# Rebalancing the last batch's tail: second-layernorm statistics for its first tile, and the SiLU/gating step of its first half

A Trainium2 kernel in raw Bass, reviewed for correctness before it was run.

## The reference

~~~python
import numpy as np
import jax
import jax.numpy as jnp
def _softmax(x, axis=-1):
    return jax.nn.softmax(x, axis=axis)
def _gelu(x):
    return jax.nn.gelu(x, approximate=True)
def _silu(x):
    return jax.nn.silu(x)
def _sigmoid(x):
    return jax.nn.sigmoid(x)
def _layernorm(x, axis=-1, eps=1e-05):
    m = jnp.mean(x, axis=axis, keepdims=True)
    v = jnp.var(x, axis=axis, keepdims=True)
    return (x - m) / jnp.sqrt(v + eps)
def _scatter_add(tgt, idx, src, axis=0):
    return tgt.at[idx].add(src)
def _segment_sum(src, seg, n):
    return jax.ops.segment_sum(src, seg, n)
kernel_name = 'mk_seq_postln_d1_jaxref_r4_98ecc4'
def setup_inputs(seed: int=0):
    np.random.seed(seed)
    _w = jnp.asarray
    def _L0_attn_setup():
        import jax, jax.numpy as jnp
        import numpy as np
        B, T, H = (4, 512, 512)
        def _wkv(time_decay, time_first, k, v):
            td = -jnp.exp(time_decay.astype(jnp.float32))
            tf = time_first.astype(jnp.float32)
            kT = jnp.swapaxes(k, 0, 1).astype(jnp.float32)
            vT = jnp.swapaxes(v, 0, 1).astype(jnp.float32)
            bd = (k.shape[0], k.shape[2])
            init = (jnp.zeros(bd, jnp.float32), jnp.zeros(bd, jnp.float32), jnp.full(bd, -1e+38, jnp.float32))
            def step(carry, kv_t):
                num, den, mx = carry
                kt, vt = kv_t
                mfo = jnp.maximum(mx, kt + tf)
                e1 = jnp.exp(mx - mfo)
                e2 = jnp.exp(kt + tf - mfo)
                out = (e1 * num + e2 * vt) / (e1 * den + e2)
                mfs = jnp.maximum(mx + td, kt)
                e1s = jnp.exp(mx + td - mfs)
                e2s = jnp.exp(kt - mfs)
                return ((e1s * num + e2s * vt, e1s * den + e2s, mfs), out)
            _, outT = jax.lax.scan(step, init, (kT, vT))
            return jnp.swapaxes(outT, 0, 1).astype(k.dtype)
        key = jax.random.key(seed)
        ks = jax.random.split(key, 10)
        s = 0.02
        return {'hidden': jax.random.normal(ks[0], (B, T, H), jnp.float32), 'time_decay': jax.random.normal(ks[1], (H,), jnp.float32), 'time_first': jax.random.normal(ks[2], (H,), jnp.float32), 'time_mix_key': jax.random.uniform(ks[3], (1, 1, H), jnp.float32), 'time_mix_value': jax.random.uniform(ks[4], (1, 1, H), jnp.float32), 'time_mix_receptance': jax.random.uniform(ks[5], (1, 1, H), jnp.float32), 'Wk': jax.random.normal(ks[6], (H, H), jnp.float32) * s, 'Wv': jax.random.normal(ks[7], (H, H), jnp.float32) * s, 'Wr': jax.random.normal(ks[8], (H, H), jnp.float32) * s, 'Wo': jax.random.normal(ks[9], (H, H), jnp.float32) * s}
    _L0_attn_in = _L0_attn_setup()
    def _L0_ffn_setup():
        import jax, jax.numpy as jnp
        import numpy as np
        H = 512
        E = 8
        K = 2
        I = 16
        key = jax.random.key(seed)
        k1, k2, k3, k4 = jax.random.split(key, 4)
        B, T = (2, 1024)
        x = jax.random.normal(k1, (B, T, H), dtype=jnp.float32)
        router_w = jax.random.normal(k2, (E, H), dtype=jnp.float32) / np.sqrt(H)
        down_w = jax.random.normal(k3, (E, I, H), dtype=jnp.float32) / np.sqrt(H)
        up_w = jax.random.normal(k4, (E, H, I), dtype=jnp.float32) / np.sqrt(I)
        return {'x': x, 'router_w': router_w, 'down_w': down_w, 'up_w': up_w}
    _L0_ffn_in = _L0_ffn_setup()
    _d = {'L0_attn_hidden': _L0_attn_in['hidden'], 'L0_attn_time_decay': _L0_attn_in['time_decay'], 'L0_attn_time_first': _L0_attn_in['time_first'], 'L0_attn_time_mix_key': _L0_attn_in['time_mix_key'], 'L0_attn_time_mix_value': _L0_attn_in['time_mix_value'], 'L0_attn_time_mix_receptance': _L0_attn_in['time_mix_receptance'], 'L0_attn_Wk': _L0_attn_in['Wk'], 'L0_attn_Wv': _L0_attn_in['Wv'], 'L0_attn_Wr': _L0_attn_in['Wr'], 'L0_attn_Wo': _L0_attn_in['Wo'], 'L0_ffn_router_w': _L0_ffn_in['router_w'], 'L0_ffn_down_w': _L0_ffn_in['down_w'], 'L0_ffn_up_w': _L0_ffn_in['up_w']}
    _x0 = _d['L0_attn_hidden']
    _d['L0_attn_hidden'] = jax.random.normal(jax.random.fold_in(jax.random.key(seed), 1), (8, 512, 512), dtype=_x0.dtype)
    del _x0
    return _d
def reference(L0_attn_hidden, L0_attn_time_decay, L0_attn_time_first, L0_attn_time_mix_key, L0_attn_time_mix_value, L0_attn_time_mix_receptance, L0_attn_Wk, L0_attn_Wv, L0_attn_Wr, L0_attn_Wo, L0_ffn_router_w, L0_ffn_down_w, L0_ffn_up_w):
    def _L0_attn_ref(hidden, time_decay, time_first, time_mix_key, time_mix_value, time_mix_receptance, Wk, Wv, Wr, Wo):
        import jax, jax.numpy as jnp
        import numpy as np
        B, T, H = (4, 512, 512)
        def _wkv(time_decay, time_first, k, v):
            td = -jnp.exp(time_decay.astype(jnp.float32))
            tf = time_first.astype(jnp.float32)
            kT = jnp.swapaxes(k, 0, 1).astype(jnp.float32)
            vT = jnp.swapaxes(v, 0, 1).astype(jnp.float32)
            bd = (k.shape[0], k.shape[2])
            init = (jnp.zeros(bd, jnp.float32), jnp.zeros(bd, jnp.float32), jnp.full(bd, -1e+38, jnp.float32))
            def step(carry, kv_t):
                num, den, mx = carry
                kt, vt = kv_t
                mfo = jnp.maximum(mx, kt + tf)
                e1 = jnp.exp(mx - mfo)
                e2 = jnp.exp(kt + tf - mfo)
                out = (e1 * num + e2 * vt) / (e1 * den + e2)
                mfs = jnp.maximum(mx + td, kt)
                e1s = jnp.exp(mx + td - mfs)
                e2s = jnp.exp(kt - mfs)
                return ((e1s * num + e2s * vt, e1s * den + e2s, mfs), out)
            _, outT = jax.lax.scan(step, init, (kT, vT))
            return jnp.swapaxes(outT, 0, 1).astype(k.dtype)
        shifted = jnp.pad(hidden, ((0, 0), (1, 0), (0, 0)))[:, :-1]
        key = hidden * time_mix_key + shifted * (1.0 - time_mix_key)
        value = hidden * time_mix_value + shifted * (1.0 - time_mix_value)
        rec = hidden * time_mix_receptance + shifted * (1.0 - time_mix_receptance)
        k = key @ Wk
        v = value @ Wv
        r = jax.nn.sigmoid(rec @ Wr)
        rwkv = _wkv(time_decay, time_first, k, v)
        return r * rwkv @ Wo
    def _L0_ffn_ref(x, router_w, down_w, up_w):
        import jax, jax.numpy as jnp
        import numpy as np
        H = 512
        E = 8
        K = 2
        I = 16
        logits = jnp.einsum('bth,eh->bte', x, router_w)
        weights = jax.nn.softmax(logits, axis=-1)
        top_w, top_idx = jax.lax.top_k(weights, K)
        topk_mask = jnp.sum(jax.nn.one_hot(top_idx, E, dtype=x.dtype), axis=-2)
        gate = weights * topk_mask
        h = jnp.einsum('bth,eih->beti', x, down_w)
        a = jax.nn.silu(h)
        expert_out = jnp.einsum('beti,ehi->beth', a, up_w)
        out = jnp.einsum('beth,bte->bth', expert_out, gate)
        return out
    x = L0_attn_hidden
    x = _layernorm(x + _L0_attn_ref(x, L0_attn_time_decay, L0_attn_time_first, L0_attn_time_mix_key, L0_attn_time_mix_value, L0_attn_time_mix_receptance, L0_attn_Wk, L0_attn_Wv, L0_attn_Wr, L0_attn_Wo), axis=-1)
    x = _layernorm(x + _L0_ffn_ref(x, L0_ffn_router_w, L0_ffn_down_w, L0_ffn_up_w), axis=-1)
    return x
_drawn_inputs = setup_inputs
def setup_inputs(seed=0):
    import zlib
    import numpy as np
    out = dict(_drawn_inputs(seed))
    spreads = {}
    factors = {'L0_attn_time_mix_key': 4.851,
     'L0_attn_time_mix_receptance': 5.471,
     'L0_attn_Wk': 3.529,
     'L0_attn_Wr': 3.493,
     'L0_attn_time_first': 3.13}
    for name, (base, spread) in spreads.items():
        noise = np.random.default_rng([zlib.crc32(name.encode()), seed]).standard_normal(out[name].shape)
        drawn = base * np.exp(spread * noise) if base else spread * noise
        out[name] = jnp.asarray(drawn.astype(out[name].dtype))
    for name, factor in factors.items():
        out[name] = (out[name] * factor).astype(out[name].dtype)
    return out
~~~

## The kernel before

This version passed the check below.

Parts that the change does not touch are left out, as marked.

~~~python
import math
from contextlib import ExitStack
import concourse.bass as bass
from concourse import mybir
F32 = mybir.dt.float32
F32R = mybir.dt.float32r
ALU = mybir.AluOpType
ACT = mybir.ActivationFunctionType
AX = mybir.AxisListType
NB, T, H = 8, 512, 512
C = H // 128
NT = T // 128
E, I = 8, 16
EI = E * I
HD = EI + E
U = NB * C
LAST = NB - 1
NEG = -1e38
EPS = 1e-5
NKT = 2 * C
NRW = 7
CLIP = 22.0
E_CLIP = math.exp(-CLIP)
TABLES = "natural_log_exp_and_others"
def rwkv_moe_postln(nc, x, xt, vec, wk, wv, wr, wo, dr, up, tri, out):
    with ExitStack() as ctx:
        def sb(name, shape, dt=F32):
            return ctx.enter_context(nc.sbuf_tensor(name, shape, dt))
        def bank(name):
            return ctx.enter_context(nc.psum_tensor(name, [128, 512], F32))
        def sem(name):
            return ctx.enter_context(nc.semaphore(name))
        WKH, WKL = sb("WKH", [128, C, H], F32R), sb("WKL", [128, C, H], F32R)
        WVH, WVL = sb("WVH", [128, C, H], F32R), sb("WVL", [128, C, H], F32R)
        WRH, WRL = sb("WRH", [128, C, H], F32R), sb("WRL", [128, C, H], F32R)
        WOH, WOL = sb("WOH", [128, C, H], F32R), sb("WOL", [128, C, H], F32R)
        DR = sb("DR", [128, C, HD])
        IDN = sb("IDN", [128, 128])
        TRI = sb("TRI", [128, E * E])
        VEC = sb("VEC", [128, 5, C])
        CST = sb("CST", [128, 7, C])
        sb("GAP0", [128, 48])
        XT = sb("XT", [128, C, T + 1])
        XN = [sb(f"XN{i}", [128, NT, H]) for i in range(2)]
        D = sb("D", [128, C, T])
        KT = sb("KT", [128, NKT, T])
        KH, KL = sb("KH", [128, C, T], F32R), sb("KL", [128, C, T], F32R)
        VH, VL = sb("VH", [128, C, T], F32R), sb("VL", [128, C, T], F32R)
        RH, RL = sb("RH", [128, C, T], F32R), sb("RL", [128, C, T], F32R)
        M = sb("M", [128, T + 1])
        sb("GAP1", [128, 8])
        EX = sb("EX", [128, 2, T])
        NUM, DEN = sb("NUM", [128, T + 1]), sb("DEN", [128, T + 1])
        NU, DQ = sb("NU", [128, T]), sb("DQ", [128, T])
        JUNK = sb("JUNK", [128, T])
        RW = sb("RW", [128, NRW, T])
        TH, TL = sb("TH", [128, C, 128], F32R), sb("TL", [128, C, 128], F32R)
        HS = [sb(f"HS{i}", [128, NT, HD]) for i in range(2)]
        GS = sb("GS", [128, 3, NT * E])
        GM = sb("GM", [128, 3, NT])
        SUM1, SQ1, LV1, RS1, NM1 = (sb(n + "1", [128, 3 * NT]) for n in ("SUM", "SQ", "LV", "RS", "NM"))
        ST, MV = sb("ST", [128, 7, 6]), sb("MV", [128, 7, 2])
        SQ2, LV2, RS2 = (sb(n + "2", [128, 3 * NT]) for n in ("SQ", "LV", "RS"))
        SUMU, NMU, ZERO = sb("SUMU", [128, 1]), sb("NMU", [128, 1]), sb("ZERO", [128, 1])
        sb("GAP2", [128, 8])
        with ExitStack() as shared:
            X1T, _, AGT, UP = (shared.enter_context(nc.sbuf_tensor(n, d, F32)) for n, d in
                               (("X1T", [128, C, T]), ("GAP3", [128, 16]), ("AGT", [128, T]), ("UP", [128, H])))
        AGL, AGH, _ = sb("AGL", [128, T], F32R), sb("AGH", [128, T], F32R), sb("X1U", [128, 2, T])
        sb("GAP4", [128, 16])
        UPH, UPL = sb("UPH", [128, H], F32R), sb("UPL", [128, H], F32R)
        PK = [bank("PK0"), bank("PK1")]
        PV, PR = bank("PV"), bank("PR")
        PP, PH, PT, PU = bank("PP"), bank("PH"), bank("PT"), bank("PU")
        UPT = KT[:, 1, :]
        TD, NTD, CC, QB = (CST[:, i, :] for i in range(4))
        KEPT = CST[:, 4:7, :]
        def full(b, which, c):
            if b == 0:
                flat = [h[:, :, :].rearrange("p n h -> p (n h)")[:, 0:T] for h in (DR, *HS)]
                return ((RW[:, 2, :], flat[0], JUNK[:, :], KT[:, NKT - 1, :]), [RW[:, 3 + i, :] for i in range(C)],
                        (AGT[:, :], UP[:, :], flat[1], flat[2]))[which][c]
            if which == 2:
                return D[:, c, :]
            return KT[:, (C * (2 * (b - 1) + which) + c) % NKT, :]
        def xn_at(t):
            b, n = divmod(t, NT)
            return XT[:, n, 1:T + 1] if b == LAST else XN[b % 2][:, n, :]
        def col(t):
            b, n = divmod(t, NT)
            i = NT * (2 if b == LAST else b % 2) + n
            return slice(i, i + 1)
        STEPS = [(b, 0, NT) for b in range(LAST)] + [(LAST, 0, NT // 2), (LAST, NT // 2, NT)]
        spare = EX[:, :, :].rearrange("p a t -> p (a t)")
        def step_of(t):
            b, n = divmod(t, NT)
            return b + (b == LAST and n >= NT // 2)
        class Part:
            def __init__(self, k):
                self.b, lo, hi = STEPS[k]
                self.tiles, self.n = range(NT * self.b + lo, NT * self.b + hi), hi - lo
                tail = self.b == LAST
                hs = spare[:, 0:NT * HD].rearrange("p (n h) -> p n h", n=NT) if tail else HS[self.b % 2]
                gs = spare[:, 640:736].rearrange("p (i e) -> p i e", i=3) if tail else GS
                gm = spare[:, 768:780].rearrange("p (i n) -> p i n", i=3) if tail else GM
                own = KT[:, 2:4, :] if k == LAST - 1 else X1T
                s1, s2, pairs = (M, DEN, NUM) if tail else (own[:, 0, :], own[:, 1, :], own[:, 1, :])
                self.s1, self.s2 = (a[:, EI * lo:EI * hi] for a in (s1, s2))
                self.gt, self.eq = (pairs[:, o + E * E * lo:o + E * E * hi] for o in (0, 256))
                self.hs = hs[:, lo:hi, :]
                self.gs = [gs[:, i, E * lo:E * hi] for i in range(3)]
                self.gm = [gm[:, i, lo:hi] for i in range(3)]
                self.agt = (DQ if tail else NU if k == LAST - 1 else AGH)[:, 128 * lo:128 * hi]
                self.turned_at = ((PK[0], PH)[lo // 2] if tail else PT if k == LAST - 1 else PU)[:, 0:128 * (hi - lo)]
            def tiled(self, a):
                return a.rearrange("p (n h) -> p n h", n=self.n)
        PARTS = [Part(k) for k in range(len(STEPS))]
        def tail_bank(t, *banks):
            return banks[t % NT][:, :]
        def projected_at(t):
            if t // NT == LAST:
                return tail_bank(t, PP, PT, PK[0], PH)
            return (PU if t // NT == LAST - 1 and t % 2 else PP)[:, :]
        def turned_at(t):
            return tail_bank(t, PK[1], PV, PK[1], PV) if t // NT == LAST else PT[:, :]
        def x1t_at(t):
            b, n = divmod(t, NT)
            if b == LAST:
                return D[:, :, 128 * n:128 * n + 128]
            if b == 0:
                return AGT[:, :].rearrange("p (c t) -> p c t", c=C)
            return X1T[:, 2 + t % 2, :].rearrange("p (c t) -> p c t", c=C)
        def hidden_at(t):
            return ((PR, PP)[t % 2] if t // NT == LAST else PH)[:, 0:HD]
        def up_at(t):
            if t // NT == LAST:
                return tail_bank(t, PT, PK[0], PK[1], PV)
            if t // NT == LAST - 1:
                return tail_bank(t, PV, PR, PP, PU)
            return tail_bank(t, PU, PK[0], PH, PU) if t // NT == LAST - 2 else PU[:, :]
        MEASURED = [NT * (LAST - 2) + 1, NT * LAST + 1, NT * LAST + 2, NT * LAST + 3]
        MEASURED1 = [NT * LAST + 1, NT * LAST + 3]
        FINISHED = [NT * LAST + 2, NT * LAST + 3]
        def normalised(t):
            return t + 1 - sum(m <= t for m in FINISHED)
        def squared(t, measured):
            return t + 1 - sum(m <= t for m in measured)
        def hs_at(t):
            p = PARTS[step_of(t)]
            return p.hs[:, t - p.tiles[0], :]
        FIRST, SPLIT = NT, NT * LAST
        ODD = 3 * C
        def by_pool(n):
            return n - (n >= ODD)
        def rw_at(u):
            b, c = divmod(u, C)
            return 2 * (C - 1) - c if b % 2 else c
        def half_at(b, c):
            return C - 1 - c if b % 2 else c
        def first_mix(which, c):
            return c + 1 + C * which if which == 2 else c + 1 + 2 * which + 2 * (c >= 2)
        def halved(t):
            return min(t, SPLIT) - FIRST
        def sems(names):
            return {n: sem("s_" + n) for n in names.split()}
        q = sems("vec ws00 ws01 ws02 ws10 ws11 ws12 ws20 ws21 ws22 wo dr up tri out0 out1 out2 out3 xt0 xt1 xt2 xt3 xn0 xn1 xn2 xn3 xm0 xm1 xm2 xm3 "
                 "rh rl7 woh wol wol1 th tl cm idn etd td cc hw lwk lwv lwr z0 om y "
                 "d kt hi lo k v r kc vc rc m w rl eb ea eq den p num bb c e rr t g ln f rw "
                 "wo_ res st1 mv1 sq1 lv1 rs1 nm1 nrp tr x1t h hc gx gm gd gr gs gw gt ge gq ga gk gg "
                 "sa se sl sg sh agd agt agc up_ res2 st2 mv2 sq2 lv2 rs2 nrm2 fin fina upx upm upc uph upl upt utc agl rl1")
        block = ctx.enter_context(nc.Block())
        SLOTS = range(U)
        def tiles_of(s):
            if s < C:
                return []
            if s < C * LAST:
                return [s - C]
            return list(range(NT * (LAST - 1), NT * LAST))[2 * (s - C * LAST):2 * (s - C * LAST) + 2]
        def batch(b):
            return 0 <= b < NB
        def gated(s):
            if s == U - 1:
                return LAST - 1
            return s // C - 2 if s % C == 1 and batch(s // C - 2) else None
        @block.sync
        def _(eng):
            def load_xt(b, c):
                if b:
                    eng.wait_ge(q["kt"], 3 * C * (b - 1) + 2 * C + c + 1)
                eng.dma_start(XT[:, c, 1:T + 1], xt[b, 128 * c:128 * c + 128, :]).then_inc(q[f"xt{c}"], 16)
            def load_xn(b, n):
                if b == LAST:
                    eng.wait_ge(q["kt"], 3 * C * NB)
                    eng.dma_start(XT[:, n, 1:T + 1], x[b, 128 * n:128 * n + 128, :]).then_inc(q[f"xt{n}"], 16)
                    return
                if b >= 2:
                    eng.wait_ge(q[f"out{n}"], 16 * (b - 1))
                eng.dma_start(XN[b % 2][:, n, :], x[b, 128 * n:128 * n + 128, :])\
                   .then_inc(q[f"x{'nm'[b % 2]}{n}"], 16)
            def store(b, n):
                if NT * b + n == FINISHED[0]:
                    eng.wait_ge(q["fin"], 1)
                else:
                    eng.wait_ge(q["nrm2"], normalised(NT * b + n))
                eng.dma_start(out[b, 128 * n:128 * n + 128, :], xn_at(NT * b + n)).then_inc(q[f"out{n}"], 16)
            def load_w(dst, src, s, lo=0, hi=H):
                eng.dma_start(dst[:, :, lo:hi], src.rearrange("(c p) n -> p c n", p=128)[:, :, lo:hi])\
                   .then_inc(q[s], 16)
            eng.dma_start(VEC[:, :, :], vec).then_inc(q["vec"], 16)
# ... lines 210 to 257 left out
            for n in range(NT):
                eng.wait_ge(q[f"out{n}"], 16 * NB)
        @block.tensor
        def _(eng):
# ... lines 262 to 513 left out
            ffn_up(t6 + 3)
            for t in range(t7, NT * NB):
                ffn_up(t)
        @block.scalar
        def _(eng):
# ... lines 519 to 560 left out
            def spread(t):
# ... lines 562 to 572 left out
                act("rs1", RS1[:, col(t)], LV1[:, col(t)], ACT.Exp, scale=-0.5)
            def spread2(t, n=1):
                cols = slice(col(t).start, col(t).start + n)
                if t in MEASURED:
                    i = MEASURED.index(t)
                    eng.wait_ge(q["mv2"], i + n)
                    eng.activation(LV2[:, cols], MV[:, i:i + n, 1], ACT.Ln, bias=EPS).then_inc(q["lv2"], n)
                else:
                    for u in range(t, t + n):
                        eng.wait_ge(q["res2"], u + 1)
                        act("sq2", JUNK[:, :] if u == t else KT[:, 0, :], xn_at(u), ACT.Square, accum_out=SQ2[:, col(u)])
                    eng.wait_ge(q["sq2"], squared(t + n - 1, MEASURED))
                    eng.activation(LV2[:, cols], SQ2[:, cols], ACT.Ln, bias=EPS, scale=1.0 / H).then_inc(q["lv2"], n)
                eng.wait_ge(q["lv2"], t + n)
# ... lines 587 to 590 left out
            def root2(t, n):
                cols = slice(col(t).start, col(t).start + n)
                eng.wait_ge(q["sq2"], squared(t + n - 1, MEASURED))
                eng.activation(LV2[:, cols], SQ2[:, cols], ACT.Ln, bias=EPS, scale=1.0 / H).then_inc(q["lv2"], n)
                eng.wait_ge(q["lv2"], t + n)
# ... lines 596 to 674 left out
            for s in SLOTS:
# ... lines 676 to 683 left out
                if j == 0 and batch(b - 3):
                    spread2(t3 + 2)
                if j == 3 and s < U - 1 and batch(b - 2):
                    spread2(t2)
                if j == 2 and batch(b + 1):
                    highs(b + 1, 0)
# ... lines 690 to 719 left out
                    highs(b + 1, 2, range(1, C - 1))
                for t in past[1:]:
                    turned(t)
                if s < U - 1:
                    decay_exps(s + 1)
                if s == 0:
                    high_weights(2)
                if j == 3 and b and batch(b + 1):
                    highs(b + 1, 2, range(C - 1, C))
                for t in now[:1] if j == 3 and b < LAST else []:
                    halve(t + 1)
                for t in past[:1]:
                    hidden_copy(t)
                if j == 3 and s < U - 1 and batch(b - 2):
                    spread2(t2 + 1)
                for t in now[:1]:
                    spread(t)
                for t in now[:1] if j < 3 and 1 < b < LAST else []:
                    halve(t + 1)
                if j == 2 and batch(b + 1):
                    highs(b + 1, 1, range(2))
                if s == C:
                    eng.wait_ge(q["wo"], 16)
                    act("woh", WOH[:, :, :], X1T[:, :, :], ACT.Copy)
                if j == 0 and batch(b - 3):
                    spread2(t3 + 3)
                if s == 3:
                    highs(1, 2, range(2, C))
                if s == 2 * C:
                    eng.wait_ge(q["up"], 16)
                    act("upx", JUNK[:, :], UP[:, :], ACT.Copy, accum_out=SUMU[:, :])
                if s == 2 * C + 1:
                    eng.wait_ge(q["upc"], 1)
                    eng.wait_ge(q["h"], NT)
                    act("uph", UPH[:, :], UP[:, :], ACT.Copy)
                for t in past[1:] if s < U - 2 else []:
                    hidden_copy(t)
                if s == U - 2:
                    last_highs(0, 1)
                    ffn_out(b - 2)
            t5, t6, t7 = (NT * (LAST - i) for i in (2, 1, 0))
            last_highs(3)
            ffn_in(LAST - 1)
            spread(t7)
            spread(t7 + 1)
            spread(t7 + 2)
            turned(t7)
            spread(t7 + 3)
            turned(t7 + 1)
            hidden_copy(t7)
            square2(t5, JUNK[:, :])
            turned(t7 + 2)
            hidden_copy(t7 + 1)
            turned(t7 + 3)
            ffn_in(LAST)
            hidden_copy(t7 + 2)
            hidden_copy(t7 + 3)
            ffn_out(LAST - 1)
            ffn_in(LAST + 1)
            root2(t5, 1)
            spread2(t5 + 1)
            square2(t5 + 2, JUNK[:, :])
            ffn_out(LAST)
            ffn_out(LAST + 1)
            square2(t5 + 3, KT[:, 0, :])
            root2(t5 + 2, 2)
            spread2(t6, 2)
            spread2(t6 + 2, 2)
            spread2(t7)
            spread2(t7 + 1, 3)
            eng.wait_ge(q["rs2"], NT * NB)
            act("fina", xn_at(t7 + 3), xn_at(t7 + 3), ACT.Copy, scale=RS2[:, col(t7 + 3)])
            eng.wait_ge(q["fina"], 1)
            eng.dma_start(out[LAST, 128 * 3:128 * 4, :], xn_at(t7 + 3)).then_inc(q["out3"], 16)
        @block.vector
        def _(eng):
            def scan_max(u):
                j = u % C
                eng.wait_ge(q["k"], u + 1)
                eng.wait_ge(q["w"], u)
                eng.tensor_tensor_scan(M[:, 1:T + 1], TD[:, j:j + 1].to_broadcast([128, T]), PK[u % 2][:, :], NEG,
                                       ALU.add, ALU.max).then_inc(q["m"], 1)
            def lead(u):
                j, pk = u % C, PK[u % 2]
                eng.wait_ge(q["m"], u + 1)
                eng.scalar_tensor_tensor(out=pk[:, :], in0=pk[:, :], scalar=NTD[:, j:j + 1],
                                         in1=M[:, 0:T], op0=ALU.add, op1=ALU.subtract).then_inc(q["w"], 1)
            def scan_den(u):
                eng.wait_ge(q["eb"], u + 1)
                eng.wait_ge(q["ea"], u + 1)
                eng.wait_ge(q["e"], u)
                eng.tensor_tensor_scan(DEN[:, 1:T + 1], PK[u % 2][:, :], EX[:, 0, :], 0.0, ALU.mult, ALU.add)\
                   .then_inc(q["den"], 1)
            def value_kept(u):
                b = EX[:, 0, :]
                eng.wait_ge(q["v"], u + 1)
                eng.wait_ge(q["den"], u + 1)
                eng.tensor_tensor(b, b, PV[:, :], ALU.mult).then_inc(q["p"], 1)
            def value_now(u):
                eng.wait_ge(q["eq"], u + 1)
                eng.wait_ge(q["p"], u + 1)
                eng.tensor_tensor(PV[:, :], EX[:, 1, :], PV[:, :], ALU.mult).then_inc(q["bb"], 1)
            def scan_num(u):
                eng.wait_ge(q["p"], u + 1)
                eng.wait_ge(q["c"], u)
                eng.tensor_tensor_scan(NUM[:, 1:T + 1], PK[u % 2][:, :], EX[:, 0, :], 0.0, ALU.mult, ALU.add)\
                   .then_inc(q["num"], 1)
            def numerator(u):
                eng.wait_ge(q["num"], u + 1)
                eng.wait_ge(q["bb"], u + 1)
                eng.wait_ge(q["rw"], u)
                eng.tensor_tensor(NU[:, :], NUM[:, 0:T], PV[:, :], ALU.add).then_inc(q["c"], 1)
            def gate(u):
                eng.wait_ge(q["e"], u + 1)
                eng.wait_ge(q["t"], u + 1)
                eng.scalar_tensor_tensor(out=PR[:, :], in0=PR[:, :], scalar=E_CLIP, in1=DQ[:, :],
                                         op0=ALU.add, op1=ALU.mult).then_inc(q["g"], 1)
            def weigh(u):
                eng.wait_ge(q["f"], u + 1)
                eng.wait_ge(q["c"], u + 1)
                if u >= NRW:
                    over = NT * ((u - NRW) // C + 1)
                    if FIRST < over <= SPLIT:
                        eng.wait_ge(q["tl"], halved(over))
                    else:
                        eng.wait_ge(q["wo_"], over)
                eng.tensor_tensor(RW[:, rw_at(u), :], NU[:, :], PR[:, :], ALU.mult).then_inc(q["rw"], 1)
            def mix(b, which, c):
                eng.wait_ge(q["d"], C * (b - 1) + c + 1)
                if which < 2:
                    i = C * (2 * (b - 1) + which) + c
                    if i >= NKT:
                        eng.wait_ge(q["lo"], by_pool(C * (3 * ((i - NKT) // (2 * C))) + (i - NKT) % (2 * C) + 1))
                if b == 1 and C * which + c == NKT - 1:
                    eng.wait_ge(q["k"], C)
                eng.scalar_tensor_tensor(out=full(b, which, c), in0=D[:, c, :], scalar=VEC[:, 2 + which, c:c + 1],
                                         in1=XT[:, c, 0:T], op0=ALU.mult, op1=ALU.add).then_inc(q["kt"], 1)
            def first_mixes(which, *chunks):
# ... lines 858 to 865 left out
            def residual(t):
                b, n = divmod(t, NT)
                if b == LAST:
                    eng.wait_ge(q[f"xt{n}"], 16 * (NB + 1))
                else:
                    eng.wait_ge(q[f"x{'nm'[b % 2]}{n}"], 16 * (b // 2 + 1))
# ... lines 872 to 883 left out
            def finish(t):
                eng.wait_ge(q["rs2"], t + 1)
                eng.tensor_scalar(xn_at(t), xn_at(t), RS2[:, col(t)], None, ALU.mult).then_inc(q["fin"], 1)
            def moments2(t):
                i = MEASURED.index(t)
                eng.wait_ge(q["res2"], t + 1)
                eng.bn_stats(ST[:, i, :], xn_at(t)).then_inc(q["st2"], 1)
# ... lines 891 to 935 left out
            def gated_low(k):
                eng.wait_ge(q["agc"], k + 1)
                eng.tensor_tensor(AGL[:, :], PARTS[k].turned_at, AGH[:, :].bitcast(F32), ALU.subtract)\
                   .then_inc(q["agl"], 1)
            def silu_of(k):
                p = PARTS[k]
                eng.wait_ge(q["sg"], k + 1)
                eng.tensor_tensor(p.tiled(p.s1), p.tiled(p.s1), p.hs[:, :, 0:EI], ALU.mult).then_inc(q["sh"], 1)
            def silu_gated(k):
                p = PARTS[k]
                eng.wait_ge(q["sh"], k + 1)
# ... lines 947 to 985 left out
                    mixes(1, 2, 0)
                for t in past[1:]:
                    residual(t)
                if j == 0 and batch(b - 3):
                    residual2(t3 + 3)
                if j == 3 and s < U - 1 and batch(b - 2):
                    residual2(t2 + 1)
                if j == 1 and b:
                    mixes(b + 1, 0, 3)
                if j == 3 and b:
                    mixes(b + 1, 2, 0)
                if j == 2 and s < U - 2 and batch(b - 2):
                    gated_low(b - 2)
                if C - 1 <= s < C * LAST:
                    gate(s)
                if s < U - 1:
                    scan_max(s + 1)
                    lead(s + 1)
                if k is not None and s < U - 1:
                    gate_top(k)
                if j == 3 and b:
                    mixes(b + 1, 2, 1)
                if not C - 1 <= s < C * LAST:
                    gate(s)
                if s == 0:
                    mixes(1, 0, 0, 1, 2, 3)
                if j == 2:
                    mixes(b + 1, 1, *(() if b else (0, 1, 2)))
                if j == 3:
                    mixes(b + 1, 2, *((2, 3) if b else ()))
                if s == U - 1:
                    gate_scores(LAST - 1)
                if s == C + 1:
                    eng.wait_ge(q["woh"], 1)
                    eng.tensor_tensor(WOL[:, 2:4, :], X1T[:, 2:4, :], WOH[:, 2:4, :].bitcast(F32), ALU.subtract)\
                       .then_inc(q["wol1"], 1)
                weigh(s)
                for t in now[:1]:
                    residual(t)
                if j == 0 and b:
                    mixes(b + 1, 0, 0, 1, 2)
                if j == 2:
                    mixes(b + 1, 1, *(range(C) if b else (3,)))
                    if s < U - 2 and batch(b - 2):
                        residual2(t2)
                if j == 3:
                    if b == 0:
                        mixes(b + 1, 2, 1, 2, 3)
                    if s < U - 1 and batch(b - 2):
                        residual2(t2 + 2)
                if s < U - 2 and gated(s + 1) is not None:
                    gate_scores(gated(s + 1))
            t5, t6, t7 = (NT * (LAST - i) for i in (2, 1, 0))
            gated_low(LAST - 2)
            gate_top(LAST - 1)
            residual(t7)
            residual(t7 + 1)
            moments(t7 + 1)
            residual(t7 + 2)
            silu_of(LAST - 1)
            residual(t7 + 3)
            moments(t7 + 3)
            silu_gated(LAST - 1)
            residual2(t5)
            residual2(t5 + 1)
            moments2(t5 + 1)
            gate_scores(LAST)
            gate_top(LAST)
            silu_of(LAST)
            silu_gated(LAST)
            gate_scores(LAST + 1)
            residual2(t5 + 2)
            gate_top(LAST + 1)
            silu_of(LAST + 1)
            silu_gated(LAST + 1)
            residual2(t5 + 3)
            for n in range(NT):
                residual2(t6 + n)
            residual2(t7)
            residual2(t7 + 1)
            moments2(t7 + 1)
            residual2(t7 + 2)
            moments2(t7 + 2)
            residual2(t7 + 3)
            moments2(t7 + 3)
            finish(t7 + 2)
        @block.gpsimd
        def _(eng):
            def difference(b, c):
                eng.wait_ge(q[f"xt{c}"], 16 * (b + 1))
                if b >= 2:
                    n = 3 * C * (b - 2) + 2 * C + c + 1
                    eng.wait_ge(q["lo"], by_pool(n))
                    if n == ODD:
                        eng.wait_ge(q["rl1"], 1)
                eng.tensor_tensor(D[:, c, :], XT[:, c, 1:T + 1], XT[:, c, 0:T], ALU.subtract).then_inc(q["d"], 1)
            def lows(b, which, chunks=range(C)):
                hi, lo = ((KH, KL), (VH, VL), (RH, RL))[which]
                for c in chunks:
                    if C * (3 * (b - 1) + which) + c + 1 == ODD:
                        continue
                    eng.wait_ge(q["hi"], C * (3 * (b - 1) + which) + c + 1)
                    eng.tensor_tensor(lo[:, c, :], full(b, which, c), hi[:, c, :].bitcast(F32), ALU.subtract)\
                       .then_inc(q["lo"], 1)
            def silu(k):
                p = PARTS[k]
                eng.wait_ge(q["sg"], k + 1)
                eng.tensor_tensor(p.tiled(p.s1), p.tiled(p.s1), p.hs[:, :, 0:EI], ALU.mult).then_inc(q["sh"], 1)
                eng.wait_ge(q["sh"], k + 1)
                eng.wait_ge(q["gg"], k + 1)
                a, o = (s.rearrange("p (n i) -> p n i", i=I) for s in (p.s1, p.s2))
                eng.tensor_tensor(o, a, p.gs[2].unsqueeze(2).to_broadcast([128, p.n * E, I]), ALU.mult)\
                   .then_inc(q["agd"], 1)
            def low_of_tile(t):
                b, n = divmod(t, NT)
                eng.wait_ge(q["th"], halved(t + 1))
                if t > FIRST:
                    eng.wait_ge(q["wo_"], t)
                i = NRW - C if b % 2 else 0
                eng.tensor_tensor(TL[:, :, :], RW[:, i:i + C, 128 * n:128 * n + 128], TH[:, :, :].bitcast(F32),
                                  ALU.subtract).then_inc(q["tl"], 1)
            def last_lows(*chunks):
                for c in chunks:
                    eng.wait_ge(q["rh"], c + 1)
                    eng.tensor_tensor(KL[:, c, :], RW[:, rw_at(C * LAST + c), :], KH[:, c, :].bitcast(F32), ALU.subtract)\
                       .then_inc(q["rl7"], 1)
            def denominator(u):
                eng.wait_ge(q["den"], u + 1)
                eng.wait_ge(q["eq"], u + 1)
                eng.wait_ge(q["g"], u)
                eng.tensor_tensor(DQ[:, :], DEN[:, 0:T], EX[:, 1, :], ALU.add).then_inc(q["e"], 1)
            def normalise(t):
                i = MEASURED1.index(t) if t in MEASURED1 else None
                total, scale = (SUM1[:, col(t)], -1.0 / H) if i is None else (MV[:, 5 + i, 0:1], -1.0)
                eng.wait_ge(q["rs1"], t + 1)
                eng.tensor_scalar(NM1[:, col(t)], total, RS1[:, col(t)], scale, ALU.mult, ALU.mult)\
                   .then_inc(q["nm1"], 1)
                eng.wait_ge(q["nm1"], t + 1)
                eng.tensor_scalar(xn_at(t), xn_at(t), RS1[:, col(t)], NM1[:, col(t)], ALU.mult, ALU.add)\
                   .then_inc(q["nrp"], 1)
            def normalise2(t):
                eng.wait_ge(q["rs2"], t + 1)
                eng.tensor_scalar(xn_at(t), xn_at(t), RS2[:, col(t)], ZERO[:, :], ALU.mult, ALU.add)\
                   .then_inc(q["nrm2"], 1)
            eng.memset(XT[:, :, 0:1], 0.0).then_inc(q["cm"], 1)
            eng.memset(IDN[:, :], 0.0).then_inc(q["cm"], 1)
            eng.memset(ZERO[:, :], 0.0).then_inc(q["cm"], 1)
            eng.wait_ge(q["cm"], 3)
# ... lines 1134 to 1142 left out
            for s in SLOTS:
# ... lines 1144 to 1146 left out
                denominator(s)
                for t in now[:1] if s == U - 3 else []:
                    low_of_tile(t)
                for t in past[1:]:
                    normalise(t)
                if s == U - 1:
                    last_lows(2)
                if C <= s < 2 * C - 2:
                    low_weights(2, s - C + 1)
                if s == C + 1:
                    eng.wait_ge(q["woh"], 1)
                    eng.tensor_tensor(WOL[:, 0:2, :], X1T[:, 0:2, :], WOH[:, 0:2, :].bitcast(F32), ALU.subtract)\
                       .then_inc(q["wol"], 1)
                if j == 0 and batch(b + 1):
                    for c in range(C):
                        difference(b + 1, c)
                if s == 0:
                    eng.wait_ge(q["kt"], 3 * C + C)
                    low_weights(0, *range(C))
                if s == 1:
                    low_weights(1, *range(C))
                if j == 0 and batch(b - 3):
                    normalise2(t3 + 2)
                if j == 2 and batch(b + 1):
                    lows(b + 1, 0)
                if s == 2 * C - 2:
                    low_weights(2, C - 1)
                if j == 3 and batch(b + 1):
                    lows(b + 1, 1, range(2, C))
                if s == 3:
                    low_weights(2, 0)
                if j == 3 and batch(b - 2) and s < U - 1:
                    normalise2(t2)
                if j == 3 and batch(b + 1):
                    lows(b + 1, 2)
                if gated(s) is not None and s < U - 1:
                    silu(gated(s))
                for t in now[:1] if j == 3 and b < LAST else []:
                    low_of_tile(t + 1)
                for t in now[1:]:
                    low_of_tile(t)
                for t in now[:1]:
                    normalise(t)
                for t in now[:1] if j < 3 and 1 < b < LAST else []:
                    low_of_tile(t + 1)
                if j == 2 and batch(b + 1):
                    lows(b + 1, 1, range(2))
                if j == 0 and batch(b - 3):
                    normalise2(t3 + 3)
                if j == 3 and batch(b - 2) and s < U - 1:
                    normalise2(t2 + 1)
                if s == 2 * C:
                    eng.wait_ge(q["upx"], 1)
                    eng.tensor_scalar(NMU[:, :], SUMU[:, :], -1.0 / H, None, ALU.mult).then_inc(q["upm"], 1)
                    eng.wait_ge(q["upm"], 1)
                    eng.tensor_scalar(UP[:, :], UP[:, :], NMU[:, :], None, ALU.add).then_inc(q["upc"], 1)
                if s == 2 * C + 1:
                    eng.wait_ge(q["uph"], 1)
                    eng.tensor_tensor(UPL[:, :], UP[:, :], UPH[:, :].bitcast(F32), ALU.subtract).then_inc(q["upl"], 1)
                if s == U - 3:
                    eng.wait_ge(q["upt"], 16)
                    eng.tensor_scalar(UPT, UPT, NMU[:, :], None, ALU.add).then_inc(q["utc"], 1)
                if s == U - 2:
                    last_lows(0, 1)
            t5, t6, t7 = (NT * (LAST - i) for i in (2, 1, 0))
            last_lows(3)
            for n in range(NT):
                normalise(t7 + n)
            for t in range(t5, NT * NB):
                if t not in FINISHED:
                    normalise2(t)
def kernel(L0_attn_hidden, L0_attn_time_decay, L0_attn_time_first, L0_attn_time_mix_key,
           L0_attn_time_mix_value, L0_attn_time_mix_receptance, L0_attn_Wk, L0_attn_Wv, L0_attn_Wr,
           L0_attn_Wo, L0_ffn_router_w, L0_ffn_down_w, L0_ffn_up_w):
    import numpy as np
    import concourse.bacc as bacc
    from concourse.bass_utils import run_bass_kernel_spmd
    x = np.ascontiguousarray(L0_attn_hidden)
    rows = [np.asarray(a).reshape(C, 128) for a in
            (L0_attn_time_decay, L0_attn_time_first, L0_attn_time_mix_key, L0_attn_time_mix_value,
             L0_attn_time_mix_receptance)]
    down = np.asarray(L0_ffn_down_w).reshape(EI, H)
    arrays = {
        "x": x,
        "xt": np.ascontiguousarray(x.transpose(0, 2, 1)),
        "vec": np.ascontiguousarray(np.stack(rows).transpose(2, 0, 1)),
        "wk": np.ascontiguousarray(L0_attn_Wk),
        "wv": np.ascontiguousarray(L0_attn_Wv),
        "wr": np.ascontiguousarray(L0_attn_Wr),
        "wo": np.ascontiguousarray(L0_attn_Wo),
        "dr": np.ascontiguousarray(np.concatenate([down, np.asarray(L0_ffn_router_w)]).T),
        "up": np.ascontiguousarray(np.asarray(L0_ffn_up_w).transpose(0, 2, 1).reshape(EI, H)),
        "tri": np.broadcast_to(np.tril(np.ones((E, E), np.float32), -1).reshape(1, E * E), (128, E * E)).copy(),
    }
    nc = bacc.Bacc("TRN2", target_bir_lowering=False, num_devices=1, dynamic_dma_scratch_size=8192)
    args = [nc.dram_tensor("in_" + n, a.shape, mybir.dt.from_np(a.dtype), kind="ExternalInput").ap()
            for n, a in arrays.items()]
    out = nc.dram_tensor("out_0", (NB, T, H), F32, kind="ExternalOutput").ap()
    rwkv_moe_postln(nc, *args, out)
    r = run_bass_kernel_spmd(nc, [{"in_" + n: a for n, a in arrays.items()}], core_ids=[0])
    return r.results[0]["out_0"]
~~~

## The change

The change evens out the work of the engines in the kernel's tail. The variance of the last batch's first tile now comes from VectorE's `bn_stats` path instead of a ScalarE `Square` with an accumulator, so ScalarE can finish the last four tiles in two pairs. To pay for that on VectorE, the SiLU product and gating of `PARTS[LAST]` move to GpSimd. There they run through the existing `silu` helper, right after the first-layernorm normalisation of the last batch.

~~~diff
--- before.py
+++ after.py
@@ -137,9 +137,9 @@
                 return tail_bank(t, PT, PK[0], PK[1], PV)
             if t // NT == LAST - 1:
                 return tail_bank(t, PV, PR, PP, PU)
             return tail_bank(t, PU, PK[0], PH, PU) if t // NT == LAST - 2 else PU[:, :]
-        MEASURED = [NT * (LAST - 2) + 1, NT * LAST + 1, NT * LAST + 2, NT * LAST + 3]
+        MEASURED = [NT * (LAST - 2) + 1] + list(range(NT * LAST, NT * NB))
         MEASURED1 = [NT * LAST + 1, NT * LAST + 3]
         FINISHED = [NT * LAST + 2, NT * LAST + 3]
         def normalised(t):
             return t + 1 - sum(m <= t for m in FINISHED)
@@ -784,10 +784,10 @@
             square2(t5 + 3, KT[:, 0, :])
             root2(t5 + 2, 2)
             spread2(t6, 2)
             spread2(t6 + 2, 2)
-            spread2(t7)
-            spread2(t7 + 1, 3)
+            spread2(t7, 2)
+            spread2(t7 + 2, 2)
             eng.wait_ge(q["rs2"], NT * NB)
             act("fina", xn_at(t7 + 3), xn_at(t7 + 3), ACT.Copy, scale=RS2[:, col(t7 + 3)])
             eng.wait_ge(q["fina"], 1)
             eng.dma_start(out[LAST, 128 * 3:128 * 4, :], xn_at(t7 + 3)).then_inc(q["out3"], 16)
@@ -1050,10 +1050,8 @@
             residual2(t5 + 1)
             moments2(t5 + 1)
             gate_scores(LAST)
             gate_top(LAST)
-            silu_of(LAST)
-            silu_gated(LAST)
             gate_scores(LAST + 1)
             residual2(t5 + 2)
             gate_top(LAST + 1)
             silu_of(LAST + 1)
@@ -1061,8 +1059,9 @@
             residual2(t5 + 3)
             for n in range(NT):
                 residual2(t6 + n)
             residual2(t7)
+            moments2(t7)
             residual2(t7 + 1)
             moments2(t7 + 1)
             residual2(t7 + 2)
             moments2(t7 + 2)
@@ -1211,8 +1210,9 @@
             t5, t6, t7 = (NT * (LAST - i) for i in (2, 1, 0))
             last_lows(3)
             for n in range(NT):
                 normalise(t7 + n)
+            silu(LAST)
             for t in range(t5, NT * NB):
                 if t not in FINISHED:
                     normalise2(t)
 def kernel(L0_attn_hidden, L0_attn_time_decay, L0_attn_time_first, L0_attn_time_mix_key,
~~~

## The check

The check is the build for the chip, then a run in the instruction-level simulator with its race detector on. The run must end, and the outputs must be finite and agree with the reference within bounds. The ways it can end:

A. it passes
B. a data race: two accesses to the same memory (SBUF, PSUM or DRAM) that nothing orders, a PSUM bank conflict among them
C. a semaphore race: a wait that different increments can meet, or an increment or clear that is not ordered with a wait and can change what the wait sees
D. deadlock or hang: instructions wait on each other for ever, whether the build finds the cycle, the simulator stops, or the run times out
E. NaN or inf turns up in an output or on the way
F. wrong values: finite, but they differ from the reference by more than the check allows
G. a read of memory that was never written or still holds another tile's data, or an access out of bounds
H. the build refuses the kernel: no space, an operand or instruction that the hardware rules do not allow, or a check of the builder such as low-precision accumulation
I. the chip stops the program with an error

## The review, before the run

Constants: `LAST` = 7, `NT` = 4, t5 = 20, t6 = 24, t7 = 28. `PARTS` has nine entries: 0–6 are whole batches, and 7 and 8 are the halves of batch 7.

**Second-layernorm statistics.** `MEASURED` becomes [21, 28, 29, 30, 31].
- Slots: `moments2` takes `ST` slots 0–4, and `spread2` reads `MV` slots 0–4. `MEASURED1` reads `MV[:, 5 + i, 0:1]`, which is 5 and 6. Both tensors have seven slots, so nothing overlaps.
- `mv2`: `spread2(t7, 2)` waits for 1+2 = 3, and `spread2(t7 + 2, 2)` waits for 3+2 = 5. VectorE issues `moments2` for 21, 28, 29, 30, 31 in that order, so the counts match.
- `lv2`: the value is 28 before the tail pairs, then 30 and 32, matching `wait_ge(q["lv2"], t + n)`.
- `sq2`: `squared` is unchanged for t ≤ 27, and tile 28 is no longer squared or waited for.
- `normalise2(28)` overwrites `xn_at(28)` only after `rs2`, which follows `mv2` and so follows the `bn_stats` read.
- Numerics: `UP` is centred, so variance and mean square agree closely. This part looks safe.

**Deadlock.** GpSimd's `silu(7)` needs `sg` ≥ 8 and `gg` ≥ 8. On the shown code, neither should depend on the later `normalise2` calls. ScalarE's `ffn_out(LAST)` needs the turned product, which can follow `silu(7)`. No cycle found.

**Buffers of `silu(7)`.** `s1` = `M[:, 0:256]`, `s2` = `DEN[:, 0:256]`, and `hs`/`gs` lie in `EX`. Part 8 uses the other column ranges. GpSimd itself did the last `DEN` read, in `denominator(31)`. The operands are sound if the waits mean what they say.

**Semaphores `sh` and `agd`: least trust.** GpSimd raises them for parts 0–5. VectorE raised them for 6, 7 and 8. Now VectorE raises 6, GpSimd raises 7, and VectorE raises 8.

- 5 to 6 is ordered: `gated_low(LAST - 2)` waits for `agc` ≥ 6, which should follow `agd` ≥ 6.
- 6 to 7 looks ordered. `normalise(t7 + 3)` needs `rs1` ≥ 32. That rests on `moments(t7 + 3)`, which comes after `silu_of(LAST - 1)` in VectorE's order. For `agd`, `gg` ≥ 8 comes from `gate_top(LAST)`, after `silu_gated(LAST - 1)`.
- 7 to 8 has no visible order. VectorE goes from `gate_top(LAST)` to `gate_scores(LAST + 1)`, `residual2(t5 + 2)`, `gate_top(LAST + 1)` and `silu_of(LAST + 1)`. That last step waits only for `sg` ≥ 9. ScalarE raises it in `ffn_in(LAST + 1)`, which precedes `ffn_out(LAST)`, so that order does not make it wait for part 7's product.

With `sh` = 7 after part 6, GpSimd issues its product and then runs `eng.wait_ge(q["sh"], k + 1)` for 8. The value 8 can come from its own product or from VectorE's part 8 product. In the second case the gating multiply may start before `M[:, 0:256]` is complete. The Trainium skill's page "GPSIMD Engine Reference" says consecutive Pool instructions do not synchronise the Q7 cores, and any same-engine dependency here rests on that wait.

`agd` has the same shape. VectorE's `silu_gated(8)` waits for `sh` ≥ 9, which needs part 7's first product but not its gating multiply. A TensorE wait for `agd` ≥ 8 can therefore be met by part 8 while `DEN[:, 0:256]` is unfinished.

In several other splits the code gives each engine its own semaphore (`wol`/`wol1`, `lo`/`rl1`, `nrm2`/`fin`). This move does not.

What could close the gap is in elided code. One candidate is an `agd` wait inside `ffn_in`. The other is TensorE placing the transpose of part 7 before `ffn_up(t5 + 2)`, which would order `residual2(t5 + 2)` after `silu(7)`. Both look unlikely: part 8 has its own columns, and the operands of `ffn_up(t5 + 2)` are ready early.

In the likely timing GpSimd finishes first and the values come out right, so the detector should be what stops the run. A plain data race report is the nearest alternative.

A 0.17, B 0.08, C 0.69, D 0.02, E 0.005, F 0.02, G 0.005, H 0.005, I 0.005

Forecast: C

## The result

The version failed with a semaphore race.

~~~text
SemaphoreRace: DVE (I-5883) increments semaphore 206:s_sh from 8 to 9 and is not ordered after Pool (I-6616)'s wait for it >= 8, which can be met by Pool (I-6614) (incremented it to 8) and also by this update: on hardware the wait may pass after either.
~~~

## The repair

A later version passed the same check. Against the failing version:

~~~diff
--- before.py
+++ after.py
@@ -933,18 +933,20 @@
                 eng.wait_ge(q["gk"], k + 1)
                 eng.scalar_tensor_tensor(out=p.gs[2], in0=p.gs[2], scalar=2.0, in1=p.gs[1],
                                          op0=ALU.is_lt, op1=ALU.mult).then_inc(q["gg"], 1)
             def gated_low(k):
                 eng.wait_ge(q["agc"], k + 1)
                 eng.tensor_tensor(AGL[:, :], PARTS[k].turned_at, AGH[:, :].bitcast(F32), ALU.subtract)\
                    .then_inc(q["agl"], 1)
             def silu_of(k):
                 p = PARTS[k]
+                if k > LAST:
+                    eng.wait_ge(q["agd"], LAST + 1)
                 eng.wait_ge(q["sg"], k + 1)
                 eng.tensor_tensor(p.tiled(p.s1), p.tiled(p.s1), p.hs[:, :, 0:EI], ALU.mult).then_inc(q["sh"], 1)
             def silu_gated(k):
                 p = PARTS[k]
                 eng.wait_ge(q["sh"], k + 1)
                 eng.wait_ge(q["gg"], k + 1)
                 a, o = (s.rearrange("p (n i) -> p n i", i=I) for s in (p.s1, p.s2))
                 eng.tensor_tensor(o, a, p.gs[2].unsqueeze(2).to_broadcast([128, p.n * E, I]), ALU.mult)\
                    .then_inc(q["agd"], 1)
~~~

## Why

**Cause.** The change removes `silu_of(LAST)` and `silu_gated(LAST)` from VectorE and adds `silu(LAST)` to GpSimd's tail. VectorE keeps `silu_of(LAST + 1)` and `silu_gated(LAST + 1)`. These steps share one pair of semaphores: the products count on `sh`, the gating multiplies on `agd`.

**Count of `sh`.** Each part adds one.
- GpSimd's loop runs `silu(gated(s))` for s = 9, 13, 17, 21, 25 and 29, which are parts 0 to 5. Part 6 falls on s = 31 = `U - 1`, which `s < U - 1` excludes.
- VectorE's `silu_of(LAST - 1)` is part 6, so `sh` is 7.
- GpSimd's `silu(7)` should make it 8, and VectorE's `silu_of(8)` should make it 9.

Inside `silu(7)`, the line `eng.wait_ge(q["sh"], k + 1)` waits for 8, meaning "part 7's product is done".

**What was lost.** Before the change VectorE ran both halves in one program order: `silu_of(LAST)`, then the wait for 8 in `silu_gated(LAST)`, then `silu_of(LAST + 1)`. The increment for part 8 could not precede that wait.

After the change the wait is on GpSimd and the increment for part 8 is on VectorE. The wait shown before that increment is `eng.wait_ge(q["sg"], k + 1)` with k = 8, and the message establishes that no order to GpSimd's wait comes from it or from anything earlier. With `sh` at 7, either product can supply the eighth increment.

The tool says this directly. Pool I-6614 "incremented it to 8", the wait at I-6616 is for 8, and DVE I-5883, which takes it "from 8 to 9", could also have met that wait. In the simulated run the increments came in the intended order. The fault is that nothing guarantees it.

**Repair.** In `silu_of`, the lines

`if k > LAST:`
`eng.wait_ge(q["agd"], LAST + 1)`

make part 8 wait for `agd` ≥ 8. Only k = 8 is affected, since `silu_of` runs for 6 and 8.

- `agd` counts parts too. VectorE's own contribution for part 8 comes later in its program order, so the value 8 requires GpSimd's gating multiply of part 7.
- In GpSimd's order that multiply follows the wait for `sh` ≥ 8. The increment to 9 is therefore ordered after the wait. This is a real dependency, not a silenced check.
- The same wait puts `silu_gated(8)` after part 7's gating, so `agd` also counts 7 before 8. The review had raised that second ambiguity; the tool reported only `sh`.
- It adds no cycle on the shown code. `silu(7)` needs `gg` ≥ 8; of VectorE's gating helpers, whose bodies are mostly left out, both `gate_scores(LAST)` and `gate_top(LAST)` run earlier in its order. The repaired version ran to the end.

**Unrelated lines.** The new `MEASURED` list, `spread2(t7, 2)`, `spread2(t7 + 2, 2)` and `moments2(t7)` stay as they were in the version that passes.

**Not settled.** The lines holding the increment of `sg`, the bodies of `gate_scores` and `gate_top`, and the consumers of `agd` are left out. How close the two products come in time is therefore unknown, as is whether `agd` would have been reported next. A separate semaphore for part 8 might also work (not run).

## On a chip

The hazard is real in principle: the tool message says that "on hardware the wait may pass after either", and by the code an early part 8 could also let `agd` reach 8 before `DEN[:, 0:256]` is finished, so that a consumer relying on that count alone could read unfinished data (the consumers are left out). Nothing shown establishes that VectorE would ever get ahead on a chip. For the reported GpSimd wait alone the damage is unclear, because both Pool instructions use the same partitions and so the same cores.

## The review in hindsight

The review was right. The deciding step was listing, part by part, which engine raises `sh`, and then asking for an order at each change of engine: "7 to 8 has no visible order." It named the exact wait, the value 8 and both increments that could meet it, as the tool then did.

One supporting argument was too strong. The review cited the Trainium skill's "GPSIMD Engine Reference" beside the statement that "any same-engine dependency here rests on that wait". That page describes stale reads when an instruction reads partitions that a different core wrote. Here the product and the gating multiply work on the same partitions, so the citation does not show that the multiply would read an incomplete `M[:, 0:256]`. The firmer harm was the one the review gave next, through `agd`.

It also stated that ScalarE raises `sg` in `ffn_in(LAST + 1)`, although that helper's body is left out. Of `sg` the forecast needed that it can reach 9 without being ordered after GpSimd's wait for `sh` ≥ 8, and the message bears that out.

## What to carry to other kernels

When a step moves to another engine, list every semaphore it increments and write down which engine supplies each count, in order. At every point where the supplier changes, look for a dependency that keeps the next increment behind any wait for the previous count, or behind the increment that supplies that count; program order gave this for free while one engine made both increments and the wait between them. If there is none, one cure is to make the later supplier wait for something the earlier one raises after that wait, as the repair does with `agd`; check that nothing else can supply the count it waits for.
